# A change to a kernel

A Trainium2 kernel in Tile for eight cores. Each change is traced through the code before it is run; then its result is given, and at the end why.

## The inputs

From the reference program:

~~~python
kernel_name = 'mk_macaron_d1_jaxref_r4_27bbfe'
~~~

The reference program's inputs, by name, type and shape, before any split over the cores:

~~~text
L0_attn_hidden_states: bfloat16 [2, 1024, 512]
L0_attn_Wq: bfloat16 [512, 1024]
L0_attn_Wk: bfloat16 [512, 1024]
L0_attn_Wv: bfloat16 [512, 2048]
L0_attn_Wg: bfloat16 [512, 2048]
L0_attn_Ws: bfloat16 [512, 1024]
L0_attn_Wo: bfloat16 [2048, 512]
L0_attn_g_norm_weight: bfloat16 [128]
L0_ffn_w_router: bfloat16 [2, 512]
L0_ffn_w_fc: bfloat16 [2, 2048, 512]
L0_ffn_w_proj: bfloat16 [2, 512, 2048]
~~~

## The kernel

This version passes the check below.

~~~python
from concourse import mybir
import concourse.bass as bass
from concourse.libnrt import PhysicalAddress
from concourse.replica_groups import get_dma_mask_from_physical, logical_to_physical_core_id
F32 = mybir.dt.float32
BF = mybir.dt.bfloat16
I32 = mybir.dt.int32
CAP = 160
AF = mybir.ActivationFunctionType
ALU = mybir.AluOpType
AX = mybir.AxisListType
CORES = ("core_a", "core_b", "hbm")
GROUPS = [list(range(8))]
def input_shard_spec():
    return {
        "L0_attn_hidden_states": ("core_a", None, None),
        "L0_attn_Wq": (None, CORES),
        "L0_attn_Wk": (None, CORES),
        "L0_attn_Wv": (None, CORES),
        "L0_attn_Wg": (None, CORES),
        "L0_attn_Ws": (None, CORES),
    }
def kernel(tc, ins, outs):
    nc = tc.nc
    PS = bass.MemoryType.PSUM
    x_d = ins["L0_attn_hidden_states"]
    out_d = outs[0]
    with (
        tc.sbuf_pool(name="const", bufs=1) as const,
        tc.sbuf_pool(name="wts", bufs=1) as wts,
        tc.sbuf_pool(name="acts", bufs=1) as acts,
        tc.sbuf_pool(name="small", bufs=3) as small,
    ):
        x_sb = acts.tile([128, 2, 512], BF, name="x_sb")
        me = nc.scalar.partition_id()
        x_v = x_d[0, :, :].rearrange("(t q p) d -> q p t d", t=2, q=4)
        nc.scalar.dma_start(out=x_sb[:], in_=x_v[bass.ds(me % 4, 1), :, :, :].rearrange("o p t d -> (o p) t d"))
        wr = const.tile([128, 2, 512], BF, name="wr")
        nc.scalar.dma_start(out=wr[:], in_=ins["L0_ffn_w_router"][:, :].flatten().unsqueeze(0).broadcast_to([128, 1024]).rearrange("p (e d) -> p e d", e=2))
        wfc = wts.tile([128, 2, 4, 2048], BF, name="wfc")
        wpj = wts.tile([128, 2, 16, 512], BF, name="wpj")
        for e, lo, n in ((0, 0, 512), (0, 512, 512), (0, 1024, 1024), (1, 0, 1024), (1, 1024, 1024)):
            nc.sync.dma_start_transpose(wfc[:, e, :, lo:lo + n], ins["L0_ffn_w_fc"][e, lo:lo + n, :])
        for e, dh, lo, n in ((0, 0, 0, 2048), (1, 0, 0, 2048), (0, 1, 0, 2048), (1, 1, 0, 1024), (1, 1, 1024, 1024)):
            nc.sync.dma_start_transpose(wpj[:, e, lo // 128:(lo + n) // 128, dh * 256:dh * 256 + 256], ins["L0_ffn_w_proj"][e, dh * 256:dh * 256 + 256, lo:lo + n])
        gw_b = const.tile([128, 1], BF, name="gw_b")
        nc.scalar.dma_start(out=gw_b[:], in_=ins["L0_attn_g_norm_weight"][:].unsqueeze(1))
        wA = wts.tile([128, 4, 896], BF, name="wA")
        for nm, lo, w in (("Ws", 512, 128), ("Wq", 768, 128), ("Wk", 640, 128), ("Wv", 0, 256), ("Wg", 256, 256)):
            nc.sync.dma_start(out=wA[:, :, lo:lo + w], in_=ins["L0_attn_" + nm][:, :].rearrange("(k p) c -> p k c", p=128))
        wo = wts.tile([128, 16, 512], BF, name="wo")
        nc.sync.dma_start(out=wo[:], in_=ins["L0_attn_Wo"][:, :].rearrange("(k p) c -> p k c", p=128))
        ident = const.tile([128, 128], BF, name="ident")
        ones = const.tile([128, 128], BF, name="ones")
        tri = const.tile([128, 128], BF, name="tri")
        zeros = const.tile([128, 512], BF, name="zeros")
        nc.gpsimd.memset(zeros[:], 0.0)
        mhalf = const.tile([128, 8], F32, name="mhalf")
        nc.vector.memset(ones[:], 1.0)
        nc.vector.memset(mhalf[:], -0.5)
        nc.gpsimd.affine_select(out=tri[:], in_=ones[:], pattern=[[1, 128]], compare_op=ALU.is_ge, fill=0.0, base=0, channel_multiplier=-1)
        nc.gpsimd.affine_select(out=ident[:], in_=tri[:], pattern=[[-1, 128]], compare_op=ALU.is_ge, fill=0.0, base=0, channel_multiplier=1)
        bds = [const.tile([128, 2, 2, 192], BF, name=f"bd{i}") for i in range(3)]
        for t_ in bds:
            nc.gpsimd.memset(t_[:], 0.0)
        mask4 = const.tile([128, 4, 128], BF, name="mask4")
        gw = const.tile([128, 1], F32, name="gw")
        wdiff = const.tile([128, 512], F32, name="wdiff")
        def late_constants():
            for i in range(4):
                nc.gpsimd.tensor_copy(mask4[:, i, :], tri[:])
            nc.gpsimd.tensor_scalar(out=gw[:], in0=gw_b[:], scalar1=0.5, scalar2=None, op0=ALU.mult)
        iota = const.tile([128, 256], BF, name="iota")
        itok = const.tile([128, 2, 2], F32, name="itok")
        thr = const.tile([128, 1], F32, name="thr")
        nc.vector.memset(thr[:], float((CAP - 128) ** 2) + 0.5)
        wsum = const.tile([128, 1], F32, name="wsum")
        nc.gpsimd.iota(iota[:], pattern=[[1, 256]], base=0, channel_multiplier=0, allow_small_or_imprecise_dtypes=True)
        nc.gpsimd.iota(itok[:, :, 0], pattern=[[128, 2]], base=0, channel_multiplier=1, allow_small_or_imprecise_dtypes=True)
        nc.vector.tensor_scalar(out=itok[:, :, 1], in0=itok[:, :, 0], scalar1=-1.0, scalar2=-768.0, op0=ALU.mult, op1=ALU.add)
        late_constants()
        xnT = [acts.tile([128, 4, 128], BF, name=f"xnT{t}") for t in range(2)]
        mv = acts.tile([128, 2, 2], F32, name="mv")
        nb = acts.tile([128, 2], F32, name="nb")
        rs = acts.tile([128, 2], F32, name="rs")
        dl = acts.tile([128, 2], F32, name="dl")
        dc = acts.tile([128, 2], F32, name="dc")
        m1 = acts.tile([128, 2], BF, name="m1")
        xn = acts.tile([128, 2, 512], BF, name="xn")
        junk = acts.tile([128, 512], BF, name="junk")
        x1 = acts.tile([128, 2, 512], F32, name="x1")
        x2 = acts.tile([128, 2, 512], F32, name="x2")
        def rsqrt(out, in_, n):
            nc.gpsimd.tensor_tensor(out=out, in0=in_, in1=mhalf[:, 0:n], op=ALU.pow)
        def keep_warm(n, scratch, rhs):
            for _ in range(n):
                nc.tensor.matmul(scratch, ident[:], rhs, start=True, stop=True, skip_group_check=True)
        def stats(src, t, st=None):
            if st is None:
                st = small.tile([128, 6], F32, name="st")[:]
                nc.vector.bn_stats(out=st, in_=src[:, t, :])
            nc.vector.bn_aggr(out=mv[:, t, :], in_=st)
            nc.gpsimd.tensor_scalar(out=nb[:, t:t + 1], in0=mv[:, t, 1:2], scalar1=1e-5, scalar2=None, op0=ALU.add)
            rsqrt(rs[:, t:t + 1], nb[:, t:t + 1], 1)
            nc.gpsimd.tensor_scalar(out=nb[:, t:t + 1], in0=mv[:, t, 0:1], scalar1=rs[:, t:t + 1], scalar2=-1.0, op0=ALU.mult, op1=ALU.mult)
        def layernorm_T(src, t, psum, st):
            stats(src, t, st)
            nc.vector.tensor_scalar(out=xn[:, t, :], in0=src[:, t, :], scalar1=mv[:, t, 0:1], scalar2=rs[:, t:t + 1], op0=ALU.subtract, op1=ALU.mult)
            tp = psum[:].rearrange("p j (k t) -> p (j k) t", k=2)
            for k in range(4):
                nc.tensor.transpose(tp[:, k, :], xn[:, t, k * 128:(k + 1) * 128], ident[:])
            if t == 0:
                nc.scalar.copy(xnT[t][:], tp)
            else:
                nc.vector.tensor_copy(xnT[t][:], tp)
        def route(src, t):
            stats(src, t)
            nc.vector.tensor_tensor_reduce(out=junk[:], in0=src[:, t, :], in1=wdiff[:], scale=1.0, scalar=0.0, op0=ALU.mult, op1=ALU.add, accum_out=dl[:, t:t + 1])
            nc.vector.scalar_tensor_tensor(out=dc[:, t:t + 1], in0=mv[:, t, 0:1], scalar=wsum[:], in1=dl[:, t:t + 1], op0=ALU.mult, op1=ALU.subtract)
            nc.vector.tensor_scalar(out=m1[:, t:t + 1], in0=dc[:, t:t + 1], scalar1=0.0, scalar2=None, op0=ALU.is_lt)
            if t == 0:
                nc.scalar.activation(xn[:, t, :], src[:, t, :], AF.Identity, scale=rs[:, t:t + 1], bias=nb[:, t:t + 1])
            else:
                nc.vector.tensor_scalar(out=xn[:, t, :], in0=src[:, t, :], scalar1=mv[:, t, 0:1], scalar2=rs[:, t:t + 1], op0=ALU.subtract, op1=ALU.mult)
        def ffn(src, dst, done, warm):
            with (
                tc.psum_pool(name="ffn_acc", bufs=1) as pacc,
                tc.sbuf_pool(name="ffn_sb", bufs=3) as fsb,
                tc.sbuf_pool(name="ffn_one", bufs=1) as f1,
            ):
                yT = [pacc.tile([128, 2, 256], F32, name=f"yT{h}") for h in range(2)]
                P = f1.tile([128, 2, 256], BF, name="P")
                PT = f1.tile([128, 2, 256], BF, name="PT")
                pos = f1.tile([128, 2, 3], F32, name="pos")
                cf = f1.tile([128, 2], F32, name="cf")
                over = f1.tile([128, 1], I32, name="over")
                xs = [f1.tile([128, 4, CAP], BF, name=f"xs{e}") for e in range(2)]
                los = (0, 256 - CAP)
                t1 = f1.tile([128, 2], F32, name="t1")
                t2 = f1.tile([128, 1], F32, name="t2")
                def select(sel, e, lo, n):
                    for t in range(2):
                        nc.vector.tensor_scalar(out=sel[:, t, 0:n], in0=iota[:, bass.ds(lo, n)], scalar1=pos[:, t, bass.ds(e, 1)], scalar2=None, op0=ALU.is_equal)
                def gather_cols(pool, sel, n, dstT):
                    for g in range(2):
                        xp = pool.tile([128, 2, 256], F32, name="hp")
                        for k in range(2):
                            d = (2 * g + k) * 128
                            for t in range(2):
                                nc.tensor.matmul(xp[:, k, 0:n], xn[:, t, d:d + 128], sel[:, t, 0:n], start=(t == 0), stop=(t == 1))
                        (nc.scalar.copy if g == 0 else nc.vector.tensor_copy)(dstT[:, 2 * g:2 * g + 2, 0:n], xp[:, :, 0:n])
                def up(pool, sb, xs, e, s, n, a):
                    for q in range(2):
                        hp = pool.tile([128, 2, 256], F32, name="hp")
                        for m in range(2):
                            d = s * 512 + (2 * q + m) * 128
                            for k in range(4):
                                nc.tensor.matmul(hp[:, m, 0:n], wfc[:, bass.ds(e, 1), k, bass.ds(d, 128)].rearrange("p o h -> p (o h)"), xs[:, k, 0:n], start=(k == 0), stop=(k == 3))
                        o = slice(2 * q, 2 * q + 2)
                        hl = sb.tile([128, 2, n], BF, name="hl")
                        h2 = sb.tile([128, 2, n], BF, name="h2")
                        nc.scalar.activation(hl[:], hp[:, :, 0:n], AF.Relu)
                        nc.vector.tensor_add(h2[:], hp[:, :, 0:n], hl[:])
                        if q == 0 or src is x_sb:
                            last = nc.vector.tensor_mul(a[:, o, :], h2[:], h2[:])
                        else:
                            nc.gpsimd.tensor_tensor(out=a[:, o, :], in0=h2[:], in1=h2[:], op=ALU.mult)
                    return last
                def down(a, e, s, lo, n, half, last=False):
                    for m in range(4):
                        for k in range(2):
                            d = half * 256 + k * 128
                            nc.tensor.matmul(yT[half][:, k, bass.ds(lo, n)], wpj[:, bass.ds(e, 1), bass.ds(s * 4 + m, 1), d:d + 128].rearrange("p e o d -> p (e o d)"), a[:, m, :], start=False, stop=(last and m == 3), skip_group_check=True)
                with (
                    tc.psum_pool(name="ffn_h", bufs=4) as ph,
                    tc.psum_pool(name="ffn_tp", bufs=1) as ptp,
                    tc.manual_schedule(engines={mybir.EngineType.PE, mybir.EngineType.DVE}),
                ):
                    for h in range(2):
                        nc.tensor.matmul(yT[h][:].rearrange("p k s -> p (k s)"), zeros[:, 0:128], zeros[:], start=True, stop=False, skip_group_check=True)
                    warm_n, warm_rhs = warm
                    scratch = ptp.tile([128, 512], F32, name="scratch")
                    keep_warm(warm_n[0], scratch[:], warm_rhs)
                    cp = ptp.tile([128, 4], F32, name="cp")
                    nc.tensor.matmul(cp[:, 2:3], ones[:], m1[:, 0:1], start=True, stop=False)
                    nc.tensor.matmul(cp[:, 2:3], ones[:], m1[:, 1:2], start=False, stop=True)
                    nc.tensor.matmul(cp[:, 0:1], tri[:], m1[:, 0:1], start=True, stop=True)
                    nc.tensor.matmul(cp[:, 1:2], tri[:], m1[:, 1:2], start=True, stop=False)
                    nc.tensor.matmul(cp[:, 1:2], ones[:], m1[:, 0:1], start=False, stop=True)
                    keep_warm(warm_n[1], scratch[:], warm_rhs)
                    nc.vector.tensor_scalar(out=t2[:], in0=cp[:, 2:3], scalar1=-128.0, scalar2=None, op0=ALU.add)
                    nc.vector.scalar_tensor_tensor(out=over[:], in0=t2[:], scalar=t2[:], in1=thr[:], op0=ALU.mult, op1=ALU.is_gt)
                    nc.vector.tensor_sub(pos[:, :, 2], itok[:, :, 0], cp[:, 0:2])
                    nc.vector.scalar_tensor_tensor(out=pos[:, :, 0], in0=m1[:], scalar=1024.0, in1=pos[:, :, 2], op0=ALU.mult, op1=ALU.add)
                    nc.vector.tensor_mul(t1[:], m1[:], itok[:, :, 1])
                    nc.vector.scalar_tensor_tensor(out=pos[:, :, 1], in0=t1[:], scalar=1024.0, in1=pos[:, :, 2], op0=ALU.add, op1=ALU.add)
                    sel = [fsb.tile([128, 2, CAP], BF, name="sel") for e in range(2)]
                    for e in range(2):
                        select(sel[e], e, los[e], CAP)
                    for e in range(2):
                        gather_cols(ph, sel[e], CAP, xs[e])
                    ov = nc.values_load(over[0:1, 0:1], min_val=0, max_val=1, skip_runtime_bounds_check_because="a comparison gives 0 or 1")
                with tc.If(ov > 0):
                    REST = 256 - CAP
                    with (
                        tc.psum_pool(name="ffr_h", bufs=4) as phr,
                        tc.sbuf_pool(name="ffr_sb", bufs=2) as rsb,
                        tc.sbuf_pool(name="ffr_one", bufs=1) as r1,
                    ):
                        xr = r1.tile([128, 4, REST], BF, name="xr")
                        with tc.For_i(0, 2) as e:
                            lo = CAP - e * CAP
                            selr = rsb.tile([128, 2, REST], BF, name="selr")
                            select(selr, e, lo, REST)
                            gather_cols(phr, selr, REST, xr)
                            with tc.For_i(0, 4) as s:
                                ar = rsb.tile([128, 4, REST], BF, name="ar")
                                up(phr, rsb, xr, e, s, REST, ar)
                                for h in range(2):
                                    down(ar, e, s, lo, REST, h)
                a_all = f1.tile([128, 2, 16, CAP], BF, name="a_all")
                with tc.manual_schedule(engines={mybir.EngineType.PE}):
                    with tc.psum_pool(name="ffn_h2", bufs=6) as ph:
                        for e in range(2):
                            for s in range(4):
                                last = up(ph, fsb, xs[e], e, s, CAP, a_all[:, e, 4 * s:4 * s + 4, :])
                                if (e, s) == (0, 2):
                                    with tc.issue_after(last.ins):
                                        nc.vector.tensor_tensor(out=pos[:, :, 2], in0=pos[:, :, 0], in1=pos[:, :, 1], op=ALU.min)
                                        for t in range(2):
                                            nc.vector.tensor_scalar(out=P[:, t, :], in0=iota[:], scalar1=pos[:, t, 2:3], scalar2=None, op0=ALU.is_equal)
                                if (e, s) == (1, 2):
                                    pt = ph.tile([128, 2, 256], BF, name="hp")
                                    for j in range(2):
                                        for t in range(2):
                                            nc.tensor.transpose(pt[:, j, t * 128:(t + 1) * 128], P[:, t, j * 128:(j + 1) * 128], ident[:])
                                    ab = small.tile([128, 2], F32, name="ab")
                                    en = small.tile([128, 2], F32, name="en")
                                    with tc.issue_after(last.ins):
                                        nc.vector.tensor_copy(PT[:], pt[:])
                                        nc.vector.scalar_tensor_tensor(out=ab[:], in0=dc[:], scalar=-1.0, in1=dc[:], op0=ALU.mult, op1=ALU.min)
                                        nc.vector.tensor_mul(ab[:], ab[:], rs[:])
                                        nc.scalar.activation(en[:], ab[:], AF.Exp)
                                        nc.vector.tensor_scalar(out=cf[:], in0=en[:], scalar1=1.0, scalar2=8.0, op0=ALU.add, op1=ALU.mult)
                                        nc.vector.reciprocal(cf[:], cf[:])
                    with tc.psum_pool(name="ffn_y", bufs=1) as py:
                        ysT = [f1.tile([128, 2, 256], BF, name=f"ysT{h}") for h in range(2)]
                        ys = [f1.tile([128, 2, 256], BF, name=f"ys{h}") for h in range(2)]
                        yp = [py.tile([128, 2, 256], BF, name=f"yp{h}") for h in range(2)]
                        def accumulate(h, es):
                            for e, s in es:
                                down(a_all[:, e, 4 * s:4 * s + 4, :], e, s, los[e], CAP, h, e == 1 and s == 3)
                        def to_slots(h):
                            nc.scalar.copy(ysT[h][:], yT[h][:])
                            for k in range(2):
                                for j in range(2):
                                    nc.tensor.transpose(yp[h][:, j, k * 128:(k + 1) * 128], ysT[h][:, k, j * 128:(j + 1) * 128], ident[:])
                            nc.scalar.copy(ys[h][:], yp[h][:])
                        def unsort(h):
                            for t in range(2):
                                yo = py.tile([128, 256], F32, name=f"yo{h}{t}")
                                for j in range(2):
                                    nc.tensor.matmul(yo[:], PT[:, j, t * 128:(t + 1) * 128], ys[h][:, j, :], start=(j == 0), stop=(j == 1))
                                nc.vector.scalar_tensor_tensor(out=dst(t, h), in0=yo[:], scalar=cf[:, t:t + 1], in1=src[:, t, h * 256:h * 256 + 256], op0=ALU.mult, op1=ALU.add)
                            done(h, yp, yo[:])
                        blocks = [(e, s) for e in range(2) for s in range(4)]
                        accumulate(0, blocks)
                        accumulate(1, blocks[:2])
                        to_slots(0)
                        accumulate(1, blocks[2:4])
                        unsort(0)
                        accumulate(1, blocks[4:])
                        to_slots(1)
                        unsort(1)
        def attention(att, xg, oT, a2a, wo_tile):
            hs = [slice(0, 64), slice(64, 128)]
            E = att.tile([128, 8, 2, 128], BF, name="E")
            ET = att.tile([128, 8, 2, 128], BF, name="ET")
            rz = att.tile([128, 8, 256], F32, name="rz")
            rzb = att.tile([128, 8, 256], BF, name="rzb")
            def xtile(c, b, k):
                return xg[c // 4][:, b * 4 + c % 4, k, :]
            def xpair(c2, b, k):
                r = b * 4 + (c2 % 2) * 2
                return xg[c2 // 2][:, r:r + 2, k, :]
            with (
                tc.psum_pool(name="pp", bufs=1) as pp,
                tc.psum_pool(name="pset", bufs=2) as pset,
                tc.psum_pool(name="pa", bufs=1) as pa,
                tc.sbuf_pool(name="w2", bufs=2) as w2,
                tc.sbuf_pool(name="pr", bufs=2) as pr,
                tc.sbuf_pool(name="s4", bufs=4) as s4,
            ):
                P, S = {}, {}
                turn = [0]
                def bank(which=None):
                    turn[0] = 1 - turn[0] if which is None else which % 2
                    return f"ps{turn[0]}"
                ecum = [att.tile([128, 256], F32, name=f"ecum{i}") for i in range(2)]
                zs = {}
                def front_s(c2):
                    sp = pp.tile([128, 2, 2, 128], F32, name=bank())
                    for c in (2 * c2, 2 * c2 + 1):
                        for b in range(2):
                            for k in range(4):
                                nc.tensor.matmul(sp[:, c % 2, b, :], xtile(c, b, k), wA[:, k, 512:640], start=(k == 0), stop=(k == 3))
                    sc_ = w2.tile([128, 512], F32, name="sc_")
                    nc.vector.tensor_scalar(out=sc_[:], in0=sp[:].rearrange("p c b f -> p (c b f)"), scalar1=32.0, scalar2=-32.0, op0=ALU.min, op1=ALU.max)
                    nc.scalar.activation(E[:, 2 * c2:2 * c2 + 2, :, :].rearrange("p c b f -> p (c b f)"), sc_[:], AF.Exp)
                def front_z(c2):
                    if c2 % 2 == 0:
                        zs[c2 // 2] = pset.tile([128, 2, 512], F32, name="set")
                    zp = zs[c2 // 2][:, c2 % 2, :].rearrange("p (c f) -> p c f", c=2)
                    tp = pa.tile([128, 2, 2, 128], BF, name="ov")
                    for c in (2 * c2, 2 * c2 + 1):
                        Ec = E[:, c, :, :].rearrange("p b f -> p (b f)")
                        nc.tensor.matmul(zp[:, c % 2, :], tri[:], Ec, start=True, stop=(c == 0))
                        if c > 0:
                            Ep = E[:, c - 1, :, :].rearrange("p b f -> p (b f)")
                            if c == 1:
                                nc.vector.tensor_copy(ecum[1][:], Ep)
                                eb_ap = Ep
                            else:
                                eb = w2.tile([128, 256], BF, name="eb")
                                nc.vector.tensor_add(ecum[c % 2][:], ecum[(c - 1) % 2][:], Ep)
                                nc.vector.tensor_copy(eb[:], ecum[c % 2][:])
                                eb_ap = eb[:]
                            nc.tensor.matmul(zp[:, c % 2, :], ones[:], eb_ap, start=False, stop=True)
                        for b in range(2):
                            nc.tensor.transpose(tp[:, c % 2, b, :], E[:, c, b, :], ident[:])
                    nc.vector.tensor_copy(ET[:, 2 * c2:2 * c2 + 2, :, :], tp[:])
                def inverses():
                    for g in range(2):
                        nc.scalar.activation(rz[:, 4 * g:4 * g + 4, :].rearrange("p c f -> p (c f)"), zs[g][:].rearrange("p c f -> p (c f)"), AF.Ln)
                    for g in range(2):
                        nc.scalar.activation(rz[:, 4 * g:4 * g + 4, :], rz[:, 4 * g:4 * g + 4, :], AF.Exp, scale=-1.0)
                        nc.gpsimd.tensor_copy(rzb[:, 4 * g:4 * g + 4, :], rz[:, 4 * g:4 * g + 4, :])
                stp = pa.tile([128, 512], F32, name="stp")[:, 0:384].rearrange("p (b f) -> p b f", b=2)
                mask_h = mask4[:].rearrange("p (h b) t -> p h (b t)", h=2)
                def proj_alloc(c2):
                    P[c2] = [pr.tile([128, 2, 2, 128], BF, name=nm) for nm in ("qT", "kT")]
                def proj(x_of, lo, w, name):
                    ps = pp.tile([128, 2, 256], F32, name=name)
                    for b in range(2):
                        for k in range(4):
                            l, r = x_of(b, k), wA[:, k, lo:lo + w]
                            if w == 128:
                                l, r = r, l
                            nc.tensor.matmul(ps[:, b, :], l, r, start=(k == 0), stop=(k == 3))
                        yield ps
                def qk_out(c2, which, ps, early=False):
                    o_ap, i_ap = P[c2][which][:].rearrange("p c b t -> p b c t"), ps[:].rearrange("p b (c t) -> p b c t", c=2)
                    sc = (0.125, 1.0)[which]
                    if early:
                        nc.vector.tensor_scalar(out=o_ap, in0=i_ap, scalar1=sc, scalar2=None, op0=ALU.mult)
                    else:
                        nc.scalar.activation(o_ap, i_ap, AF.Copy, scale=sc)
                def proj_qk(c2, which, name):
                    return proj(lambda b, k: xpair(c2, b, k), (768, 640)[which], 128, name)
                def proj_v(ci, name):
                    return proj(lambda b, k: xtile(ci, b, k), 0, 256, name)
                def proj_g(ci, name):
                    return proj(lambda b, k: xtile(ci, b, k), 256, 256, name)
                def v_out(ci, ps, early=False):
                    V = S.setdefault(ci, {})["V"] = s4.tile([128, 2, 256], BF, name="V")
                    (nc.vector.tensor_copy if early else nc.scalar.copy)(V[:], ps[:])
                def g_tanh(ci, ps):
                    th = S[ci]["th"] = w2.tile([128, 2, 256], BF, name="th")
                    S[ci]["gps"] = ps
                    nc.scalar.activation(th[:], ps[:], AF.Tanh, scale=0.5)
                def g_out(ci):
                    G = S[ci]["G"] = s4.tile([128, 2, 256], BF, name="G")
                    nc.vector.scalar_tensor_tensor(out=G[:], in0=S[ci]["th"][:], scalar=1.0, in1=S[ci]["gps"][:], op0=ALU.add, op1=ALU.mult)
                def k_in(ci):
                    qT, kT = P[ci // 2]
                    c = ci % 2
                    if ci > 0:
                        tk = S[ci - 1]["ps"][:, 1, 384:512].bitcast(BF).rearrange("p (b t) -> p b t", b=2)
                    else:
                        tk = pp.tile([128, 2, 128], BF, name=bank())[:]
                    for b in range(2):
                        nc.tensor.transpose(tk[:, b, :], kT[:, c, b, :], ident[:])
                    S.setdefault(ci, {}).update(tk=tk, q=qT[:, c, :, :], k=kT[:, c, :, :])
                def k_out(ci):
                    K = S[ci]["K"] = s4.tile([128, 2, 128], BF, name="K")
                    nc.vector.tensor_copy(K[:], S[ci]["tk"])
                def state_copy(ci):
                    sts = S.setdefault(ci, {})["sts"] = bds[ci % 3]
                    nc.scalar.copy(sts[0:64, :, 0, :], stp[0:64, :, :])
                    nc.scalar.copy(sts[64:128, :, 1, :], stp[64:128, :, :])
                def stage_a1(ci):
                    d = S[ci]
                    ps = d["ps"] = pset.tile([128, 2, 512], F32, name="set")
                    for b in range(2):
                        for h in range(2):
                            nc.tensor.matmul(ps[:, h, b * 128:b * 128 + 128], d["k"][hs[h], b, :], d["q"][hs[h], b, :], start=True, stop=True)
                def mask1(ci):
                    ps = S[ci]["ps"]
                    a1s = S[ci]["a1s"] = w2.tile([128, 4, 128], BF, name="a1s")
                    nc.vector.tensor_mul(a1s[:].rearrange("p (h b) t -> p h (b t)", h=2), ps[:, :, 0:256], mask_h)
                def stage_state(ci):
                    d = S[ci]
                    for b in range(2):
                        for h in range(2):
                            nc.tensor.matmul(stp[hs[h], b, 0:64], d["K"][:, b, hs[h]], E[:, ci, b, hs[h]], start=(ci == 0 and b == 0), stop=True, skip_group_check=True)
                            nc.tensor.matmul(stp[hs[h], b, 64:192], E[:, ci, b, hs[h]], d["V"][:, b, h * 128:(h + 1) * 128], start=False, stop=True, skip_group_check=True)
                def stage_a2(ci):
                    d = S[ci]
                    okp = d["ps"][:, 0, 256:512]
                    for b in range(2):
                        if ci > 0:
                            nc.tensor.matmul(okp[:, b * 128:b * 128 + 128], d["q"][:, b, :], d["sts"][:, b, :, 0:64], start=True, stop=False, skip_group_check=True)
                        for h in range(2):
                            nc.tensor.matmul(okp[:, b * 128 + h * 64:b * 128 + h * 64 + 64], d["a1s"][:, 2 * h + b, :], E[:, ci, b, hs[h]], start=(ci == 0), stop=True, skip_group_check=True)
                def scores_max(ci):
                    okp = S[ci]["ps"][:, 0, 256:512]
                    ok = S[ci]["ok"] = w2.tile([128, 4, 64], F32, name="ok")
                    nc.vector.tensor_mul(ok[:].rearrange("p i m -> p (i m)"), okp, rz[:, ci, :])
                    mx = S[ci]["mx"] = s4.tile([128, 4], F32, name="mx")
                    nc.vector.tensor_reduce(out=mx[:], in_=ok[:], axis=AX.X, op=ALU.max)
                def scores_exp(ci):
                    d = S[ci]
                    ok, mx = d["ok"], d["mx"]
                    nc.vector.tensor_tensor(out=ok[:], in0=ok[:], in1=mx[:].unsqueeze(2).broadcast_to([128, 4, 64]), op=ALU.subtract)
                    ex = d["ex"] = w2.tile([128, 4, 64], BF, name="ex")
                    nc.scalar.activation(ex[:], ok[:], AF.Exp)
                def scores_u(ci):
                    d = S[ci]
                    ex = d["ex"]
                    u = d["u"] = w2.tile([128, 2, 128], BF, name="u")
                    nc.vector.tensor_mul(u[:].rearrange("p b f -> p (b f)"), ex[:].rearrange("p i m -> p (i m)"), rzb[:, ci, :])
                def stage_u(ci):
                    d = S[ci]
                    tu = d["ps"][:, 1, 256:384].bitcast(BF)
                    for b in range(2):
                        nc.tensor.transpose(tu[:, b * 128:b * 128 + 128], d["u"][:, b, :], ident[:])
                def u_out(ci):
                    d = S[ci]
                    tu = d["ps"][:, 1, 256:384].bitcast(BF)
                    uT = d["uT"] = w2.tile([128, 2, 128], BF, name="uT")
                    nc.vector.tensor_copy(uT[:].rearrange("p b t -> p (b t)"), tu)
                def stage_b1(ci):
                    d = S[ci]
                    for b in range(2):
                        for h in range(2):
                            nc.tensor.matmul(d["ps"][:, h, b * 128:b * 128 + 128], ET[hs[h], ci, b, :], d["uT"][hs[h], b, :], start=True, stop=True)
                def mask2(ci):
                    d = S[ci]
                    a2s = d["a2s"] = w2.tile([128, 4, 128], BF, name="a2s")
                    nc.vector.tensor_mul(a2s[:].rearrange("p (h b) t -> p h (b t)", h=2), d["ps"][:, :, 0:256], mask_h)
                def scores_sum(ci):
                    d = S[ci]
                    sm = d["sm"] = s4.tile([128, 4], F32, name="sm")
                    nc.vector.reduce_sum(out=sm[:], in_=d["ex"][:], axis=AX.X)
                def stage_b2(ci):
                    d = S[ci]
                    uT, a2s = d["uT"], d["a2s"]
                    ov = d["ov"] = pa.tile([128, 4, 128], F32, name="ov")
                    for b in range(2):
                        if ci > 0:
                            nc.tensor.matmul(ov[:, 2 * b:2 * b + 2, :], uT[:, b, :], d["sts"][:, b, :, 64:192], start=True, stop=False, skip_group_check=True)
                        for h in range(2):
                            nc.tensor.matmul(ov[:, 2 * b + h, :], a2s[:, 2 * h + b, :], d["V"][:, b, h * 128:(h + 1) * 128], start=(ci == 0), stop=True, skip_group_check=True)
                def squares(ci, lo, hi):
                    d = S[ci]
                    if lo == 0:
                        d["ms"] = s4.tile([128, 4], F32, name="ms")
                    sq = w2.tile([128, 128], BF, name="sq")
                    for i in range(lo, hi):
                        nc.scalar.activation(sq[:], d["ov"][:, i, :], AF.Square, accum_out=d["ms"][:, i:i + 1])
                def gated(ci):
                    d = S[ci]
                    og = d["og"] = s4.tile([128, 4, 128], BF, name="og")
                    nc.vector.tensor_mul(og[:].rearrange("p i v -> p (i v)"), d["ov"][:].rearrange("p i v -> p (i v)"), d["G"][:].rearrange("p b f -> p (b f)"))
                def norm(ci):
                    d = S[ci]
                    sm = d["sm"]
                    s2 = s4.tile([128, 4], F32, name="s2")
                    nc.vector.scalar_tensor_tensor(out=s2[:], in0=sm[:], scalar=1e-5, in1=sm[:], op0=ALU.mult, op1=ALU.mult)
                    nc.vector.scalar_tensor_tensor(out=s2[:], in0=d["ms"][:], scalar=1.0 / 128, in1=s2[:], op0=ALU.mult, op1=ALU.add)
                    f = d["f"] = s4.tile([128, 4], F32, name="f")
                    rsqrt(f[:], s2[:], 4)
                    if ci < 6:
                        dg = d["dg"] = w2.tile([128, 4, 128], BF, name="dg")
                        nc.gpsimd.tensor_tensor(out=dg[:], in0=ident[:].unsqueeze(1).broadcast_to([128, 4, 128]), in1=f[:].unsqueeze(2).broadcast_to([128, 4, 128]), op=ALU.mult)
                def stage_c(ci, name):
                    d = S[ci]
                    to = pp.tile([128, 2, 2, 128], F32, name=name)
                    if ci >= 6:
                        d["dg"] = w2.tile([128, 4, 128], BF, name="dg")
                    for i in range(4):
                        if ci >= 6:
                            nc.vector.tensor_scalar(out=d["dg"][:, i, :], in0=ident[:], scalar1=d["f"][:, i:i + 1], scalar2=None, op0=ALU.mult)
                        nc.tensor.matmul(to[:, i // 2, i % 2, :], d["og"][:, i, :], d["dg"][:, i, :], start=True, stop=True)
                    nc.scalar.activation(oT[ci // 4][:].rearrange("p (b s) h t -> p b s h t", b=2)[:, :, ci % 4, :, :], to[:], AF.Copy, scale=gw[:])
                with tc.manual_schedule(engines={mybir.EngineType.Activation}):
                    front_s(0)
                    front_s(1)
                    front_z(0)
                    front_s(2)
                    front_z(1)
                    front_s(3)
                    front_z(2)
                    front_z(3)
                    inverses()
                proj_alloc(0)
                for which in (1, 0):
                    *_, ps = proj_qk(0, which, bank())
                    qk_out(0, which, ps, True)
                k_in(0)
                k_out(0)
                *_, ps = proj_v(0, bank())
                v_out(0, ps, True)
                EN = mybir.EngineType
                gps = None
                with tc.manual_schedule(engines={EN.PE}):
                    for i in range(8):
                        more, prev, nxt = i < 6, i > 0, i < 7
                        if more and i % 2 == 0:
                            proj_alloc(i // 2 + 1)
                        x, y_ = f"ps{i % 2}", f"ps{1 - i % 2}"
                        pv = proj_v(i + 1, x) if nxt else None
                        if prev:
                            stage_u(i - 1)
                        stage_a1(i)
                        if prev:
                            u_out(i - 1)
                            g_tanh(i - 1, gps)
                        mask1(i)
                        if i > 1:
                            norm(i - 2)
                        if prev:
                            g_out(i - 1)
                        if nxt:
                            stage_state(i)
                            state_copy(i + 1)
                            next(pv)
                        if prev:
                            stage_b1(i - 1)
                            mask2(i - 1)
                        if nxt:
                            v_out(i + 1, next(pv), i == 0)
                        stage_a2(i)
                        scores_max(i)
                        if more:
                            pq = proj_qk(i // 2 + 1, 1 - i % 2, y_)
                            next(pq)
                        if prev:
                            stage_b2(i - 1)
                            squares(i - 1, 0, 1)
                        scores_exp(i)
                        if prev:
                            gated(i - 1)
                            squares(i - 1, 1, 2)
                        if more:
                            qk_out(i // 2 + 1, 1 - i % 2, next(pq))
                        if prev:
                            squares(i - 1, 2, 4)
                        scores_u(i)
                        if nxt:
                            k_in(i + 1)
                            k_out(i + 1)
                        scores_sum(i)
                        *_, gps = proj_g(i, x)
                        if i > 1:
                            stage_c(i - 2, y_)
                        if i == 5:
                            a2a(0)
                with tc.manual_schedule(engines={EN.PE, EN.DVE, EN.Activation}):
                    stage_u(7)
                    u_out(7)
                    norm(6)
                    g_tanh(7, gps)
                    stage_b1(7)
                    mask2(7)
                    g_out(7)
                    wo0 = wo_tile(0, pa, "stp")
                    wo0(0, 2)
                    stage_b2(7)
                    squares(7, 0, 4)
                    wo0(2, 6)
                    stage_c(6, "ps0")
                    norm(7)
                    gated(7)
                    wo0(6, 9)
                    scratch = pp.tile([128, 512], F32, name="ps1")
                    stage_c(7, "ps0")
                    a2a(1)
                    wo0(9, 16)
                with tc.manual_schedule(engines={EN.PE}):
                    keep_warm(5, scratch[:], oT[1][:, 0:2, :, :].rearrange("p s h t -> p (s h t)"))
        def body(cc):
            nc.vector.tensor_sub(wdiff[:], wr[:, 1, :], wr[:, 0, :])
            nc.scalar.activation(xn[:, 0, :], wdiff[:], AF.Copy, accum_out=wsum[:])
            for t in range(2):
                route(x_sb, t)
            sts = [const.tile([128, 2, 6], F32, name=f"sts{t}") for t in range(2)]
            def send_x(h, yp, scratch):
                for t in range(2):
                    nc.vector.bn_stats(out=sts[t][:, h, :], in_=x1[:, t, h * 256:h * 256 + 256])
                if h == 0:
                    return
                for t in range(2):
                    layernorm_T(x1, t, yp[t], sts[t][:])
                    inc = cc.remote_dma_broadcast_einops(xg[t][:].rearrange("p r k t -> p r (k t)"), xnT[t][:].rearrange("p k t -> p (k t)"), remote_sem=cc.sems[t], repeat="R p f -> S p R f")
                    cc.wait_inc(cc.sems[t], inc, acquire=[xg[t][:]])
                keep_warm(16, scratch, xn[:, 1, 0:256])
            ffn(x_sb, lambda t, h: x1[:, t, h * 256:h * 256 + 256], send_x, ((8, 3), x_sb[:, 0, :]))
            def a2a(t):
                inc = cc.remote_dma_broadcast_einops(oR[t][:].rearrange("p r h t -> p r (h t)"), oT[t][:].rearrange("p s h t -> p s (h t)"), remote_sem=cc.sems[2 + t], rearrange="R p S f -> S p R f")
                cc.wait_inc(cc.sems[2 + t], inc, acquire=[oR[t][:]])
            def wo_tile(t, psum, name):
                po = psum.tile([128, 512], F32, name=name)
                def some(lo, hi):
                    for f in range(lo, hi):
                        nc.tensor.matmul(po[:], oR[t][:, f // 2, f % 2, :], wo[:, f, :], start=(f == 0), stop=(f == 15))
                    if hi == 16:
                        nc.vector.tensor_add(x2[:, t, :], x1[:, t, :], po[:])
                        route(x2, t)
                return some
            with tc.sbuf_pool(name="att", bufs=1) as att:
                attention(att, xg, oT, a2a, wo_tile)
            with (
                tc.psum_pool(name="pwo", bufs=1) as pwo,
                tc.manual_schedule(engines={mybir.EngineType.PE, mybir.EngineType.DVE}),
            ):
                dl1, st1 = sts[0][:, 0, 0:2], sts[1][:]
                for h in range(2):
                    hc = slice(h * 256, h * 256 + 256)
                    po = pwo.tile([128, 256], F32, name=f"po{h}")
                    for f in range(16):
                        nc.tensor.matmul(po[:], oR[1][:, f // 2, f % 2, :], wo[:, f, hc], start=(f == 0), stop=(f == 15))
                    nc.vector.tensor_add(x2[:, 1, hc], x1[:, 1, hc], po[:])
                    nc.vector.bn_stats(out=st1[:, h, :], in_=x2[:, 1, hc])
                    if h == 1:
                        stats(x2, 1, st1)
                    nc.vector.tensor_tensor_reduce(out=junk[:, hc], in0=x2[:, 1, hc], in1=wdiff[:, hc], scale=1.0, scalar=0.0, op0=ALU.mult, op1=ALU.add, accum_out=dl1[:, h:h + 1])
                nc.vector.scalar_tensor_tensor(out=dc[:, 1:2], in0=mv[:, 1, 0:1], scalar=wsum[:], in1=dl1[:, 0:1], op0=ALU.mult, op1=ALU.subtract)
                nc.vector.tensor_tensor(out=m1[:, 1:2], in0=dc[:, 1:2], in1=dl1[:, 1:2], op=ALU.is_lt)
                nc.vector.tensor_scalar(out=xn[:, 1, :], in0=x2[:, 1, :], scalar1=mv[:, 1, 0:1], scalar2=rs[:, 1:2], op0=ALU.subtract, op1=ALU.mult)
                nc.vector.tensor_sub(dc[:, 1:2], dc[:, 1:2], dl1[:, 1:2])
            def send_y(h, yp, scratch):
                nc.scalar.dma_start(out=o_v[h, 0, :, :, 0, :].rearrange("t p d -> p t d"), in_=y[h][:])
                for arm in tc.SwitchCoreId([mybir.EngineType.Pool]):
                    node, r = arm.node_id_4, arm.logical % 8
                    phys = [logical_to_physical_core_id(arm.logical - r + i, node) for i in range(8)]
                    masks = [get_dma_mask_from_physical(p, phys[0]) for p in phys]
                    if r == 0:
                        cc.wait_inc(cc.sems[4 + h], sum(bin(m).count("1") for m in masks[1:]), acquire=[xg[h][:]])
                    else:
                        to = PhysicalAddress.from_phys(phys[0], node_id=node)
                        cc.remote_dma(xg[h][:, r, :, :].rearrange("p k t -> p (k t)"), y[h][:].rearrange("p t d -> p (t d)"), remote_sem=cc.sems[4 + h], pid=to.pnc, routing_id=to.rid, dma_engine_mask=masks[r])
                if h == 0:
                    store(0)
            ffn(x2, lambda t, h: y[h][:, t, :], send_y, ((4, 5), oR[1][:, 0:2, :, :].rearrange("p r h t -> p (r h t)")))
        xg = [acts.tile([128, 8, 4, 128], BF, name=f"xg{t}") for t in range(2)]
        oT = [acts.tile([128, 8, 2, 128], BF, name=f"oT{t}") for t in range(2)]
        oR = [acts.tile([128, 8, 2, 128], BF, name=f"oR{t}") for t in range(2)]
        y = [acts.tile([128, 2, 256], BF, name=f"y{h}") for h in range(2)]
        o_v = out_d[:, :, :].rearrange("b (t q p) (h d) -> h b t p q d", t=2, q=4, h=2)
        def store(h):
            every = xg[h][:].rearrange("p r k t -> p r (k t)").rearrange("p r (t d) -> p r t d", t=2)
            for b in range(2):
                lo = 1 if b == 0 else 0
                for t in range(2):
                    nc.sync.dma_start(out=o_v[h, b, t, :, lo:4, :], in_=every[:, 4 * b + lo:4 * b + 4, t, :])
        with tc.collective(replica_groups=GROUPS, shared_outs=[xg[0][:], xg[1][:], oR[0][:], oR[1][:]], sems=6) as cc:
            body(cc)
            store(1)
~~~

## The check

Each version is built for the chip and then run in the instruction-level simulator with its race detector on. The run must end, and the outputs must be finite and agree with the reference within bounds. A version can fail by a data race, a semaphore race, a deadlock, NaN or inf, wrong values, a read of memory that it has not written, or a refusal by the build. The simulator fills memory that was never written with NaN and refuses most reads of bytes that still belong to an earlier tile. Tile gives a tile its slot at its first write; tiles of one tag take their slots in the order in which the code first writes them, while other ready work may be reordered; a deadlock over slots is found when the kernel is built.

## Change 1, to the kernel above

~~~diff
--- before.py
+++ after.py
@@ -265,11 +265,11 @@
                             done(h, yp, yo[:])
                         blocks = [(e, s) for e in range(2) for s in range(4)]
                         accumulate(0, blocks)
-                        accumulate(1, blocks[:2])
+                        accumulate(1, blocks[:1])
                         to_slots(0)
-                        accumulate(1, blocks[2:4])
+                        accumulate(1, blocks[1:3])
                         unsort(0)
-                        accumulate(1, blocks[4:])
+                        accumulate(1, blocks[3:])
                         to_slots(1)
                         unsort(1)
         def attention(att, xg, oT, a2a, wo_tile):
@@ -588,7 +588,7 @@
                     a2a(1)
                     wo0(9, 16)
                 with tc.manual_schedule(engines={EN.PE}):
-                    keep_warm(5, scratch[:], oT[1][:, 0:2, :, :].rearrange("p s h t -> p (s h t)"))
+                    keep_warm(5, scratch[:], S[7]["og"][:].rearrange("p i v -> p (i v)"))
         def body(cc):
             nc.vector.tensor_sub(wdiff[:], wr[:, 1, :], wr[:, 0, :])
             nc.scalar.activation(xn[:, 0, :], wdiff[:], AF.Copy, accum_out=wsum[:])
@@ -641,29 +641,33 @@
                 nc.vector.tensor_sub(dc[:, 1:2], dc[:, 1:2], dl1[:, 1:2])
             def send_y(h, yp, scratch):
                 nc.scalar.dma_start(out=o_v[h, 0, :, :, 0, :].rearrange("t p d -> p t d"), in_=y[h][:])
+                for piece in ((0, 2),) if h == 0 else ((0, 1), (1, 2)):
+                    send_part(h, *piece)
+                    store(h, *piece)
+            def landing(h, t0, t1):
+                buf = xg[0][:].rearrange("p r k t -> p r (k t)") if h == 0 else oT[t0][:].rearrange("p r h t -> p r (h t)")
+                return buf.rearrange("p r (t d) -> p r t d", d=256)
+            def send_part(h, t0, t1):
+                sem, dst = cc.sems[4 + h + t0], landing(h, t0, t1)
                 for arm in tc.SwitchCoreId([mybir.EngineType.Pool]):
                     node, r = arm.node_id_4, arm.logical % 8
                     phys = [logical_to_physical_core_id(arm.logical - r + i, node) for i in range(8)]
                     masks = [get_dma_mask_from_physical(p, phys[0]) for p in phys]
                     if r == 0:
-                        cc.wait_inc(cc.sems[4 + h], sum(bin(m).count("1") for m in masks[1:]), acquire=[xg[h][:]])
+                        cc.wait_inc(sem, sum(bin(m).count("1") for m in masks[1:]), acquire=[dst.rearrange("p r t d -> p (r t d)")])
                     else:
                         to = PhysicalAddress.from_phys(phys[0], node_id=node)
-                        cc.remote_dma(xg[h][:, r, :, :].rearrange("p k t -> p (k t)"), y[h][:].rearrange("p t d -> p (t d)"), remote_sem=cc.sems[4 + h], pid=to.pnc, routing_id=to.rid, dma_engine_mask=masks[r])
-                if h == 0:
-                    store(0)
+                        cc.remote_dma(dst[:, r, :, :].rearrange("p t d -> p (t d)"), y[h][:, t0:t1, :].rearrange("p t d -> p (t d)"), remote_sem=sem, pid=to.pnc, routing_id=to.rid, dma_engine_mask=masks[r])
+            def store(h, t0, t1):
+                for b in range(2):
+                    lo = 1 if b == 0 else 0
+                    for t in range(t0, t1):
+                        nc.sync.dma_start(out=o_v[h, b, t, :, lo:4, :], in_=landing(h, t0, t1)[:, 4 * b + lo:4 * b + 4, t - t0, :])
             ffn(x2, lambda t, h: y[h][:, t, :], send_y, ((4, 5), oR[1][:, 0:2, :, :].rearrange("p r h t -> p (r h t)")))
         xg = [acts.tile([128, 8, 4, 128], BF, name=f"xg{t}") for t in range(2)]
         oT = [acts.tile([128, 8, 2, 128], BF, name=f"oT{t}") for t in range(2)]
         oR = [acts.tile([128, 8, 2, 128], BF, name=f"oR{t}") for t in range(2)]
         y = [acts.tile([128, 2, 256], BF, name=f"y{h}") for h in range(2)]
         o_v = out_d[:, :, :].rearrange("b (t q p) (h d) -> h b t p q d", t=2, q=4, h=2)
-        def store(h):
-            every = xg[h][:].rearrange("p r k t -> p r (k t)").rearrange("p r (t d) -> p r t d", t=2)
-            for b in range(2):
-                lo = 1 if b == 0 else 0
-                for t in range(2):
-                    nc.sync.dma_start(out=o_v[h, b, t, :, lo:4, :], in_=every[:, 4 * b + lo:4 * b + 4, t, :])
-        with tc.collective(replica_groups=GROUPS, shared_outs=[xg[0][:], xg[1][:], oR[0][:], oR[1][:]], sems=6) as cc:
+        with tc.collective(replica_groups=GROUPS, shared_outs=[xg[0][:], xg[1][:], oR[0][:], oR[1][:], oT[0][:], oT[1][:]], sems=7) as cc:
             body(cc)
-            store(1)
~~~

### Trace

1. The hunks.
   - `accumulate(1, ...)`: the splits become `blocks[:1]`, `blocks[1:3]` and `blocks[3:]`. They touch PSUM `yT[1]` and the PE order in both `ffn` calls.
   - `keep_warm(5, ...)`: its moving operand changes from `oT[1]` to `S[7]["og"]`.
   - `send_y`: the send and store are split into `landing`, `send_part` and `store`. h=0 uses `xg[0]` and `cc.sems[4]`; h=1 uses `oT[0]` with `sems[5]` and `oT[1]` with `sems[6]`.
   - The outer `store` and the final `store(1)` go; stores now run inside the collective.
   - `shared_outs` gains `oT[0]` and `oT[1]`; `sems=7`.

2. Accumulation order. `blocks` holds (0,0) to (0,3), then (1,0) to (1,3). The pieces are {0}, {1,2} and {3,...,7}: eight blocks, each once. `stop` needs `e == 1 and s == 3`, which is block 7, the last trip of the last piece. Zero matmuls opened both `yT` banks, and every `down` has `start=False`, so the order of additions into `yT[1]` is unchanged. `to_slots(0)` reads `yT[0]`, finished by `accumulate(0, blocks)`. The PE order is still transposes of half 0, more `yT[1]`, unsort of half 0, the rest. Could PE wait on something behind itself? The transposes wait for an ACT copy of `yT[0]`, and the unsort waits for an ACT copy of `yp[0]`. Neither needs a later PE instruction.

3. Banks in that block. `yT` takes two, `yp0` and `yp1` two, and the four `yo{h}{t}` four: eight. The hunk adds no tile. Closed.

4. Warm-up operand. `og` is `s4.tile([128, 4, 128], BF, name="og")`, and `"p i v -> p (i v)"` gives 512 bf16 columns, as many as the old 2·2·128. The output `scratch` is [128, 512] F32, 2 KiB, one bank, and PE reads SBUF. Is `og` of chunk 7 written and alive? `gated(7)` writes it on DVE, and `stage_c(7, "ps0")` already reads it as a stationary operand before this point. With four slots and chunk 7 the last, nothing takes its slot, and the `keep_warm` line is still inside the `with` that opens `s4`. `scratch` has tag "ps1"; its predecessor is `proj_g(7, x)` with x = "ps1", last read by `g_out(7)`, and no later tile has that tag. Closed.

5. Why that read matters. Remaining uses of `oT` up to the landing are the ACT write in `stage_c` and the source of `a2a(t)`. The old warm-up would have been a third: a PE read of rows 0 and 1, with nothing telling a peer that it had ended. The hunk removes it.

6. Can a peer write core 0's `oT` too early? Peer r writes `dst[:, r, :, :]`, row r of core 0's `oT[t0]`. The previous reader of that row is core 0's all-to-all, `rearrange="R p S f -> S p R f"`: the source row S goes to core S, into slot R. So row r of core 0 is read only for the transfer to core r, which is the very core that later overwrites it. A transfer to another peer s still in flight reads row s, disjoint bytes. Row 0, which core 0 sends to itself, is never a landing row.

7. Does peer r know that its row has been read? Its Pool runs `cc.wait_inc(cc.sems[2 + t], inc, acquire=[oR[t][:]])` for the full increment, core 0's contribution included. The Trainium skill's DMA page says that only the full count means all data has landed, so an arrived row has been read. After that come `wo_tile` (t=0) or the `po` matmuls (t=1), `x2`, the whole second `ffn`, `y[1]`, and only then `cc.remote_dma`. Both t=0 and t=1 feed the second `ffn`, since `cp` sums both `m1` columns. Read before write holds for both landings.

8. Could core 0 itself write `oT` later? `oT[0]` receives chunks 0 to 3; `stage_c(3)` comes at i=5, just before `a2a(0)`. `oT[1]` receives 4 to 7; `stage_c(7)` comes before `a2a(1)`. Every local write precedes the send, and so precedes step 7's chain. Locally, the acquire on `oT` follows the send as a tracked access, and the send needs nothing from the second `ffn`.

9. Semaphores. h=0 with t0=0 gives 4; h=1 gives 4+1+0=5 and 4+1+1=6. Indices 0 to 6 fit `sems=7`. Each is waited on once. Core 0 waits for `sum(bin(m).count("1") for m in masks[1:])`, and each of seven peers makes one `remote_dma` per semaphore with `dma_engine_mask=masks[r]`. Could increments of piece 1 satisfy piece 0? They go to semaphore 6, not 5, so no. The Trainium skill warns about two in-flight DMAs sharing one semaphore; here each piece has its own.

10. Deadlock between pieces. Every core runs piece (0,1), its stores, then piece (1,2). Peers wait for nothing from core 0 in `send_part`. Core 0's Pool waits for 5, then 6, both sent unconditionally. The stores are on the SP queue and block no Pool send. Each piece waits for the half of `y[1]` that it reads, because `done` is traced after both t trips of `unsort`.

11. Shapes. For h=0, `xg[0]` viewed as 8 rows of 512 splits into t=2, d=256. For h=1, an `oT` row of 2·128=256 splits into t=1, d=256. The source `y[1][:, 0:1, :]` flattens to 256, equal to `dst[:, r, :, :]` flattened; for h=0 both are 512. The acquire flattens to 4096 or 2048 contiguous elements. In `store`, `t - t0` is 0 for both h=1 pieces, and 0 or 1 for h=0.

12. Values on core 0. Row r=4b+q goes to `o_v[h, b, t, :, q, :]`, with q from 1 for b=0 and from 0 for b=1; the ACT queue's DMA of `y[h]` writes b=0, q=0. For h=1, piece t takes `y[1][:, t, :]` and is stored at the same t. The DRAM regions are disjoint and cover everything.

13. Other cores run the stores too and read their own `oT`, where they receive nothing. Is every row written there? `stage_c` writes `[:, :, ci % 4, :, :]` for both b, so four chunks fill all eight rows with finite bf16. `xg[0]` was filled by the earlier broadcast. No unwritten read.

14. Names and scope. `landing`, `send_part` and `store` are defined in `body` after `send_y` but before the `ffn(x2, ...)` call that runs it. `oT`, `xg`, `y` and `o_v` are assigned in `kernel` before `body(cc)`. No call to the removed outer `store` remains; `store(1)` went with it, and h=1 is stored inside `send_y`.

15. `oT` in `shared_outs` is also written locally by ACT inside the collective, which `xg` and `oR` are not. The code of `tc.collective` is not printed, so whether it restricts this cannot be traced. As printed, the entry handshake comes before those local writes, and step 7 orders the remote ones after them.

16. Weighing. The riskiest access is the remote write of `y[1]` into row r of core 0's `oT`. It closes with `rearrange="R p S f -> S p R f"` together with the wait on `cc.sems[2 + t]`, and with the warm-up moved to `og`. The residual doubt is the builder's treatment of a locally written shared tile, or a detector coarser than rows. No fault follows from the printed lines; the forecast is that it passes.

Verdict before the run: it passes the check (chance of passing: 82 in 100).

### Result

The version failed with a data race.

~~~text
concourse.bass_interp.WorkerRaceCondition: Worker process crashed during simulation: 1 (exit code 1)
Worker 1 raised bass_rust.RaceCondition: Multi-core race on oT1_181: prior op issued by core 0, current op issued by core 7 (detected on core 0)
WRITE(oT1_181) without proper synchronization with prior op READ(oT1_181) that updates DMAHOSTGEN0_88 to 32, but this WRITE only waited on DMAHOSTGEN0_88 >= 16. The prior op reads the source of core 0's remote-DMA group 4: 8 of 8 directions arrived; core 0 semaphore 104: arrival value 12, this WRITE is ordered after 0; core 6 semaphore 104: arrival value 12, this WRITE is ordered after 0; core 3 semaphore 104: arrival value 12, this WRITE is ordered after 0; core 5 semaphore 104: arrival value 12, this WRITE is ordered after 0; core 7 semaphore 104: arrival value 12, this WRITE is ordered afte [cut]
Prior Instruction I-1956 :  PL RemoteDMABroadcastHostgenTriggerAnt wait:S[Activation_88]>=119 out=[dt.bfloat16@oR1_183_set:[[2048, 128], [1, 2048]]] in=[dt.bfloat16@oT1_181_set:[[2048, 128], [1, 2048]]] contiguous_bytes=512 remote_sem=104 remote_sem_name=collective_3_88 local_sem_update=SyncUpdate(sync_type='semaphore', id=120, ant_name='DMAHOSTGEN0_88', update_mode='sem-add-imm', update_value=16, update_reg=None) src_stride_d=512 src_stride_i=262144 src_stride_j=0 dst_stride_s=512 dst_stride_i=262144 dst_stride_j=0 dim_i=128 dim_j=1 dst_shared=False cce=0 cce_dtype=0 replica_group_size=8 port [cut]
[cut]
~~~

## Trying a fix

The prior op is core 0's `a2a(1)`: it reads `oT[1]`, all 2048 elements, into `oR[1]`, with semaphore 104 (`collective_3_88`) and local completion `DMAHOSTGEN0_88` at 32. The current op is core 7's write into `oT[1]`, ordered only after 16. For cores 0, 6, 3 and 5 the arrival is 12 and the write follows 0; core 7's value is cut. Of that read, `sems[3]` on core 7 proves only core 0's transfer to core 7, so step 6's row argument does not order the write after the whole read. The `oT[t0]` landing set this off, and `oT[0]` repeats the slip with `a2a(0)`. A landing needs prior uses that each sender's chain covers. `xg[1]` supplies it: core 0's PE reads end before its `a2a(1)`. Its contiguous halves keep two pieces.

~~~diff
--- before.py
+++ after.py
@@ -646,6 +646,6 @@
                     store(h, *piece)
             def landing(h, t0, t1):
-                buf = xg[0][:].rearrange("p r k t -> p r (k t)") if h == 0 else oT[t0][:].rearrange("p r h t -> p r (h t)")
-                return buf.rearrange("p r (t d) -> p r t d", d=256)
+                buf = xg[h][:, 4 * t0:4 * t1, :, :].rearrange("p r k t -> p (r k t)")
+                return buf.rearrange("p (r t d) -> p r t d", r=8, d=256)
             def send_part(h, t0, t1):
                 sem, dst = cc.sems[4 + h + t0], landing(h, t0, t1)
@@ -670,4 +670,4 @@
         y = [acts.tile([128, 2, 256], BF, name=f"y{h}") for h in range(2)]
         o_v = out_d[:, :, :].rearrange("b (t q p) (h d) -> h b t p q d", t=2, q=4, h=2)
-        with tc.collective(replica_groups=GROUPS, shared_outs=[xg[0][:], xg[1][:], oR[0][:], oR[1][:], oT[0][:], oT[1][:]], sems=7) as cc:
+        with tc.collective(replica_groups=GROUPS, shared_outs=[xg[0][:], xg[1][:], oR[0][:], oR[1][:]], sems=7) as cc:
             body(cc)
~~~

No peer writes `oT` any more. Each half of `xg[1]` holds 8 rows of 256, 2048 contiguous elements, with its own semaphore. Peer r now lands in bytes that another core's broadcast wrote; core 0's full wait on `sems[1]`, its PE reads and `a2a(1)` precede the landing through `sems[3]`. The new risks are that cross-sender write order and piece 1 landing while piece 0 is stored from disjoint bytes. Neither looks open, so a pass is likely. Chance of passing: 85 in 100.

The patched version passed the check.

The pass confirms that halves of `xg[1]` close the reported race; the patched version was not run on a chip. It ends the reported conflict by moving the write out of `oT`, adds no wait, and gives up only `oT` as landing. The sentence "`oT[0]` repeats the slip with `a2a(0)`" is false by the printed code. On every core the matmuls of `wo0(0, 2)`, which wait for the full count of `sems[2]`, come before `stage_c(7)` in PE order, and `a2a(1)` sends what `stage_c(7)` produced. A peer that holds the full count of `sems[3]` is therefore ordered after `a2a(0)` had arrived at all eight receivers. Nothing comparable follows `a2a(1)`, so only the landing in `oT[1]` lacked an order. The forecast's "Peer r now lands in bytes that another core's broadcast wrote" fails for core 7's second piece, which lies in its own row 7.

## Why change 1 failed

The deciding rule is the detector's: one all-to-all send is one read of its whole source, so a later write to any part of it must follow the sender's own completion or the arrivals at every receiver. Of an all-to-all send, a receiver's full count covers only what came to that receiver.

Before the change no peer wrote `oT`. `xg[1]`, the landing of `y[1]`, was never a source of a send.

By the code, core 7 writes only row 7. `rearrange="R p S f -> S p R f"` (`src_stride_d=512`, one row) sends row 7 to core 7 alone, and core 7's matmuls on `oR[1]` wait for its full count before `y[1]` exists. On a chip those bytes have been read by then, so only the checker objects.

The trace in hindsight. Steps 6 and 7 went wrong as a forecast of the check. The row argument, "the very core that later overwrites it", holds for bytes, but "Read before write holds for both landings" assumed, for `oT[1]`, that the detector judges one direction at a time. Step 16 named "a detector coarser than rows" and gave it too little weight. Its "It closes with" and "No fault follows from the printed lines" were wrong for this check: nothing printed orders core 7 after the arrivals of `a2a(1)` at the other receivers, or after core 0's own completion of it.

Steps 7 and 10 also misread `cc.wait_inc`: "Its Pool runs" and "Core 0's Pool waits for 5, then 6" are false. By default it executes nothing; this core's later reads and writes of the `acquire` buffers wait, here PE's reads of `oR[1]` and the SP stores. The conclusions drawn there do not depend on a Pool wait.

The printed part of the message does not report the same pattern on `oT[0]`. The patched version lands in neither `oT` tile.

To carry over. When a buffer that was the source of an all-to-all becomes the landing of a peer's write, check that the writer is ordered after the whole send, either by the sender's own completion or by the arrivals at all eight receivers, and not only after its own row arrived: the detector treats the send as one read. A tile that is only received into and read locally avoids this question, though its earlier writes and local reads must still be ordered before the landing.
